# A change to a kernel

A Trainium2 kernel in raw Bass. Each change is traced through the code before it is run; then its result is given, and at the end why.

## The inputs

From the reference program:

~~~python
kernel_name = 'mk_adj_preln_d2_adj_r2_fe60d5'
~~~

The reference program's inputs, by name, type and shape:

~~~text
x: float32 [64, 128, 128]
adj: float32 [128, 128]
L0_gnn_W: float32 [128, 384]
L1_gnn_Wg0: float32 [128, 128]
L1_gnn_bg0: float32 [128]
L1_gnn_Wg1: float32 [128, 128]
L1_gnn_bg1: float32 [128]
L1_gnn_Wih: float32 [4, 512, 128]
L1_gnn_Whh: float32 [4, 512, 128]
L1_gnn_bih: float32 [4, 512]
L1_gnn_bhh: float32 [4, 512]
~~~

## The kernel

This version passes the check below. Parts that the changes do not touch are left out, as marked.

~~~python
from contextlib import ExitStack
import concourse.bass as bass
from concourse import mybir
F32 = mybir.dt.float32
F32R = mybir.dt.float32r
BF16 = mybir.dt.bfloat16
ALU = mybir.AluOpType
ACT = mybir.ActivationFunctionType
AX_X = mybir.AxisListType.X
ds = bass.ds
LN_EPS = 1e-5
MASKED = -1e30
BANK = 512
MAX_SKIP = 4
def gnn_block(
    nc: bass.Bass,
    x: bass.AP,
    adj: bass.AP,
    W_qkv: bass.AP,
    Wg0: bass.AP,
    bg0: bass.AP,
    Wg1: bass.AP,
# ... lines 23 to 28 left out
):
    B, N, D = x.shape
    P = 128
    assert N == P and D == P
    HEADS = 4
    HD = D // HEADS
    SCALE = float(HD) ** -0.5
    GB = BANK // N
    GROUPS = B // GB
    GT = GB * N
    GATES = 4
    BATCHES = {1: 4, 2: 8, 3: 8, 4: 16}
    CHUNKS = {p: B // cb for p, cb in BATCHES.items()}
    LOOPED = {1: 7, 2: 3, 3: 2, 4: 0}
    SLOTS = {1: 2, 2: 4, 3: 6, 4: 4}
    def slots_of(p, t, chunk):
        if p in (2, 3):
            return 2 * t + (t + chunk) % 2, 2 * (t - 1) + (t - 1 + chunk) % 2
        return chunk % SLOTS[p], chunk % SLOTS[p]
    OUT = "out"
    def width(p):
        return BATCHES[p] * (N // p)
    class Item:
        def __init__(self, p, t, chunk, n, par, buf, slots, later, steps, needs, ahead):
            self.needs, self.ahead = needs, ahead
            self.p, self.t, self.chunk, self.n = p, t, chunk, n
            self.par = par
            self.buf = buf
            self.slots = slots
            self.later, self.steps = later, steps
        def moved(self, rounds, items):
            later = sum(1 for i in items if i.t != 0)
            return Item(self.p, self.t, self.chunk + rounds * 2, self.n + rounds * len(items), self.par, self.buf, self.slots,
                        self.later + rounds * later, self.steps + rounds * len(items),
                        self.needs + rounds * self.ahead, self.ahead)
# ... lines 64 to 85 left out
    def straight(p, t, chunk):
        segments.append((1, [made(p, t, chunk)]))
# ... lines 88 to 126 left out
    with ExitStack() as ctx:
        def sb(name, shape, dt=F32):
            return ctx.enter_context(nc.sbuf_tensor(name, shape, dt))
        def sem(name):
            return ctx.enter_context(nc.semaphore(name))
        X = sb("X", [P, B, D])
        H_hi = sb("H_hi", [P, B * N], F32R)
        H_lo = sb("H_lo", [P, B * N], F32R)
        W_hi = sb("W_hi", [P, 2, MAX_SKIP, GATES * P], F32R)
# ... lines 136 to 140 left out
        adjT = sb("adjT", [P, N])
        wqkv = sb("wqkv", [P, 3 * D])
        wg = sb("wg", [P, 2, D])
        bg_rows = sb("bg_rows", [1, 2, D])
        bg_hi = sb("bg_hi", [1, 2, D], F32R)
        bg_lo = sb("bg_lo", [1, 2, D], F32R)
        ones_row = sb("ones_row", [1, P], F32R)
        ones_f = sb("ones_f", [1, P])
        bias_rows = sb("bias_rows", [2 * MAX_SKIP * GATES, P])
        bias_2 = sb("bias_2", [P, 2 * MAX_SKIP * GATES])
        bias = sb("bias", [P, MAX_SKIP * GATES])
# ... lines 152 to 160 left out
        rec = sb("rec", [P, GB * HEADS])
        STATE = max(SLOTS[p] * width(p) for p in range(1, MAX_SKIP + 1))
# ... lines 163 to 165 left out
        at = [0]
        def take(n):
            v = arena[:, at[0]:at[0] + n]
            at[0] += n
            return v
        xn = take(GT).rearrange("p (b d) -> p b d", b=GB)
        xn2 = take(GT).rearrange("p (b d) -> p b d", b=GB)
        hT = take(GT)
        qT = take(GT)
        kT = take(GT)
        v_sb = take(2 * GB * HEADS * (HD + 1)).rearrange("p (s b h d) -> p s b h d", s=2, b=GB, h=HEADS)
        h2T = take(GT)
        h1T = take(GT)
        y_flat = take(GT)
        y_sb = y_flat.rearrange("p (b d) -> p b d", b=GB)
        att = take(GT)
        prob = take(HEADS * GT)
        probT = take(HEADS * GT).rearrange("p (h n) -> p h n", h=HEADS)
        C = MAX_SKIP * GATES
        wst = [X[:, B - 2 * C:B - C, :], X[:, B - C:B, :]]
        EARLY = (B - 2 * C) // GB
        at[0] = 0
# ... lines 188 to 192 left out
        ps = ctx.enter_context(nc.psum_tensor("ps", [P, 8, BANK], F32))
        psS = ps[:, 0:HEADS, :]
        psA = ps[:, 4, :]
        psB = ps[:, 5, :]
        psQ = ps[:, 6, :]
        psK = ps[:, 7, :]
        psO = ps[:, 6:8, :]
        x_loaded = sem("x_loaded")
        w_loaded = sem("w_loaded")
        lstm_w_loaded = sem("lstm_w_loaded")
        bg_loaded = sem("bg_loaded")
        ones_set = sem("ones_set")
        bg_hi_ready = sem("bg_hi_ready")
        bg_ready = sem("bg_ready")
        consts = sem("consts")
        pool_chain = sem("pool_chain")
        wT_done = sem("wT_done")
        w_hi_done = sem("w_hi_done")
        w_lo_done = sem("w_lo_done")
        adjT_done = sem("adjT_done")
        prep_done = sem("prep_done")
# ... lines 214 to 216 left out
        rstd2 = sem("rstd2")
# ... lines 218 to 222 left out
        xnT_done = sem("xnT_done")
        hT_ready = sem("hT_ready")
        q_done = sem("q_done")
        q_ready = sem("q_ready")
        k_done = sem("k_done")
        k_ready = sem("k_ready")
        v_done = sem("v_done")
        v_ready = sem("v_ready")
# ... lines 231 to 234 left out
        probT_done = sem("probT_done")
        probT_ready = sem("probT_ready")
        att_done = sem("att_done")
        rec_ready = sem("rec_ready")
        att_read = sem("att_read")
        x2_ready = sem("x2_ready")
        xn2_ready = sem("xn2_ready")
        xn2T_done = sem("xn2T_done")
        h2T_ready = sem("h2T_ready")
        y1_done = sem("y1_done")
        y1_ready = sem("y1_ready")
        z1_done = sem("z1_done")
        h1T_ready = sem("h1T_ready")
        y2_done = sem("y2_done")
        y2_ready = sem("y2_ready")
        z2_done = sem("z2_done")
        H_hi_ready = sem("H_hi_ready")
        H_ready = sem("H_ready")
# ... lines 253 to 266 left out
        def tokens(T, it):
            p, size = it.p, BATCHES[it.p] * N
            v = T[:, ds(it.chunk * size, size)].rearrange("k (b n) -> k b n", n=N)
            return v[:, :, 0:N // p * p].rearrange("k b (w q) -> k b w q", q=p)[:, :, :, it.t]
        def slot(T, it, before=0):
            w = width(it.p)
            return T[:, it.slots[before] * w:(it.slots[before] + 1) * w]
        OUT_GROUPS = BATCHES[MAX_SKIP] // GB
        class Step:
            def __init__(self, k, at=None):
                at = k if at is None else at
                self.k, self.par, self.at = k, at % 2, at
                self.front, self.mid, self.back = at < GROUPS, 1 <= at <= GROUPS, 2 <= at
                self.next1, self.next2 = at + 1 < GROUPS, at + 2 < GROUPS
                self.prep = at == 1
        def pipeline(eng, iteration):
            iteration(Step(0))
            iteration(Step(1))
            iteration(Step(2))
            iteration(Step(3))
            with eng.Fori(0, (GROUPS - 6) // 2) as r:
                iteration(Step(r * 2 + 4, 4))
                iteration(Step(r * 2 + 5, 5))
            for k in range(GROUPS - 2, GROUPS + 2):
                iteration(Step(k))
        @block.sync
        def _(sp):
            def load(g):
                sp.dma_start(X[:, ds(g * GB, GB), :],
                             x[ds(g * GB, GB), :, :].rearrange("b n d -> n b d")).then_inc(x_loaded, 16)
            load(0)
            sp.dma_start(adj_sb[:], adj).then_inc(w_loaded, 16)
            sp.dma_start(bg_rows[:, 0, :], bg0.rearrange("(a n) -> a n", a=1)).then_inc(bg_loaded, 16)
            sp.dma_start(bg_rows[:, 1, :], bg1.rearrange("(a n) -> a n", a=1)).then_inc(bg_loaded, 16)
            sp.wait_ge(x_loaded, 16)
            load(1)
            sp.dma_start(wst[0], Wih.rearrange("p (c j) i -> j (p c) i", j=P)).then_inc(lstm_w_loaded, 16)
            sp.dma_start(wst[1], Whh.rearrange("p (c j) i -> j (p c) i", j=P)).then_inc(lstm_w_loaded, 16)
            with sp.Fori(2, EARLY) as g:
                sp.wait_ge(x_loaded, g * 16)
                load(g)
            sp.wait_ge(wT_done, 2 * MAX_SKIP)
            with sp.Fori(EARLY, GROUPS) as g:
                sp.wait_ge(x_loaded, g * 16)
                load(g)
            def store(g):
                sp.dma_start(out[ds(g * GB, GB), :, :].rearrange("b n d -> n b d"),
                             X[:, ds(g * GB, GB), :]).then_inc(out_stored, 16)
            with sp.Fori(0, GROUPS - OUT_GROUPS) as g:
                sp.wait_ge(x_added, g + 1)
                store(g)
            with sp.Fori(0, OUT_GROUPS) as g:
                sp.wait_ge(out_ready, g + 1)
                store(g + (GROUPS - OUT_GROUPS))
            sp.wait_ge(out_stored, 16 * GROUPS)
        @block.gpsimd
        def _(pool):
# ... lines 324 to 326 left out
            g_.memset(ident[:], 0.0)
            g_.memset(v_sb[:, :, :, :, HD:HD + 1], 1.0).then_inc(pool_chain, 1)
            pool.wait_ge(pool_chain, 1)
            g_.affine_select(out=ident[:], in_=ident[:], compare_op=ALU.not_equal, fill=1.0, base=0,
                             pattern=[[-1, P]], channel_multiplier=1).then_inc(pool_chain, 1)
            pool.wait_ge(pool_chain, 2)
            g_.tensor_copy(ident_bf[:], ident[:]).then_inc(consts, 1)
            def rsqrt(layer, g, var, ve, done):
                pool.wait_ge(var, g + 1)
                g_.tensor_tensor(veps[:, layer, :], mv[:, layer, :, 1], eps[:], ALU.add).then_inc(ve, 1)
                pool.wait_ge(ve, g + 1)
                g_.tensor_tensor(rstd[:, layer, :], veps[:, layer, :], minus_half[:], ALU.pow).then_inc(done, 1)
            rsqrt(0, 0, var1, veps1, rstd1)
            rsqrt(0, 1, var1, veps1, rstd1)
            def iteration(s):
                if s.next2:
                    rsqrt(0, s.k + 2, var1, veps1, rstd1)
                if s.mid:
                    rsqrt(1, s.k - 1, var2, veps2, rstd2)
# ... lines 346 to 362 left out
        def _(act):
# ... lines 364 to 366 left out
            act.dma_start(bias_rows[C:2 * C, :], bhh.rearrange("p (c j) -> (p c) j", j=P)).then_inc(w_loaded, 16)
            act.dma_start(wg[:, 0, :], Wg0).then_inc(w_loaded, 16)
            act.dma_start(wg[:, 1, :], Wg1).then_inc(w_loaded, 16)
            def exp(s, half):
                act.wait_ge(shifted, s.k * 2 - 1 + half)
                part = prob[:, 2 * half * GT:2 * (half + 1) * GT]
                a_.activation(part, part, ACT.Exp, scale=SCALE).then_inc(exp_ready, 1)
            def read_probT(s, half):
                act.wait_ge(probT_done, s.k * 2 - 1 + half)
                a_.activation(probT[:, 2 * half:2 * half + 2, :], psS[:, 2 * half:2 * half + 2, :], ACT.Copy)\
                    .then_inc(probT_ready, 1)
            act.wait_ge(xnT_done, 1)
            a_.activation(hT[:], psA, ACT.Relu).then_inc(hT_ready, 1)
            def iteration(s):
                k = s.k
                if s.front:
                    act.wait_ge(q_done, k + 1)
                    a_.activation(qT[:], psQ, ACT.Copy).then_inc(q_ready, 1)
                    act.wait_ge(v_done, k + 1)
                    if s.back:
                        act.wait_ge(att_done, k - 1)
                    a_.activation(v_sb[:, s.par, :, :, 0:HD], psA.rearrange("p (b h d) -> p b h d", b=GB, h=HEADS),
                                  ACT.Copy).then_inc(v_ready, 1)
                if s.mid:
                    exp(s, 0)
                if s.front:
                    act.wait_ge(k_done, k + 1)
                    a_.activation(kT[:], psK, ACT.Copy).then_inc(k_ready, 1)
                if s.back:
                    act.wait_ge(xn2T_done, k - 1)
                    a_.activation(h2T[:], psB, ACT.Relu).then_inc(h2T_ready, 1)
                if s.next1:
                    act.wait_ge(xnT_done, k + 2)
                    a_.activation(hT[:], psA, ACT.Relu).then_inc(hT_ready, 1)
                if s.prep:
                    for m in range(2 * MAX_SKIP):
                        act.wait_ge(wT_done, m + 1)
                        a_.activation(W_hi[:, m // MAX_SKIP, m % MAX_SKIP, :], ps[:, 5 + 2 * (m % 2), :], ACT.Copy)\
                            .then_inc(w_hi_done, 1)
                if s.mid:
                    read_probT(s, 0)
                    exp(s, 1)
                if s.back:
                    act.wait_ge(y1_done, k - 1)
                    a_.activation(y_flat, psB, ACT.Copy).then_inc(y1_ready, 1)
                    act.wait_ge(z1_done, k - 1)
                    a_.activation(h1T[:], psA, ACT.Relu).then_inc(h1T_ready, 1)
                if s.mid:
                    read_probT(s, 1)
                if s.back:
                    act.wait_ge(y2_done, k - 1)
                    a_.activation(y_flat, psB, ACT.Copy).then_inc(y2_ready, 1)
                    act.wait_ge(z2_done, k - 1)
                    a_.activation(H_hi[:, ds(k * GT - 2 * GT, GT)], psA, ACT.Relu).then_inc(H_hi_ready, 1)
            pipeline(act, iteration)
            act.wait_ge(H_ready, GROUPS)
            act.wait_ge(att_read, GROUPS)
            act.wait_ge(x2_ready, GROUPS)
            a_.activation(sig_i[:, 0, 0:1], bias[:, 0:1], ACT.Sigmoid).then_inc(gate_acts, 8)
            def tanh(it):
                act.wait_ge(cells, it.steps + (2 + 1))
                act.wait_ge(h_f_ready, it.steps + 1)
                a_.activation(tanh_c[:, it.buf, 0:width(it.p)], slot(cell, it), ACT.Tanh).then_inc(tanhs, 1)
            def gates(it, prev):
                w = width(it.p)
                for j, (gate, func, to) in enumerate(((0, ACT.Sigmoid, sig_i), (2, ACT.Tanh, tanh_g),
# ... lines 433 to 441 left out
                    a_.activation(to[:, it.buf, 0:w], ps[:, 4 * it.par + j, 0:w], func, bias=bias[:, col:col + 1])\
                        .then_inc(gate_acts, 2 if it.t == 0 and j == 1 else 1)
                    if j == 0 and prev and prev.t != OUT:
                        tanh(prev)
            def visit(it, prev):
                if it and it.t != OUT:
                    gates(it, prev)
                elif prev and prev.t != OUT:
                    tanh(prev)
                if it and it.t == OUT and it.chunk < CHUNKS[MAX_SKIP] - 1:
                    for j in range(OUT_GROUPS):
                        act.wait_ge(gate_sums, it.n * 4 + (j + 1))
                        a_.activation(h_out[:, j, :], ps[:, 4 * it.par + j, :], ACT.Copy).then_inc(gate_acts, 1)
            walk(act, visit)
        @block.tensor
        def _(pe):
            mm = nc.tensor.matmul
            def transposed(to, src, n=GB):
                for b in range(n):
                    last = nc.tensor.transpose(to[:, b * P:(b + 1) * P], src[:, b, :], ident[:])
                return last
            pe.wait_ge(consts, 1)
            pe.wait_ge(w_loaded, 16 * 6)
            nc.tensor.transpose(ps[:, 0, 0:P], adj_sb[:], ident[:])
            nc.tensor.transpose(ps[:, 0, P:P + 2 * C], bias_rows[:], ident[0:2 * C, 0:2 * C]).then_inc(adjT_done, 1)
            def graph_linear(layer, hT_in):
                psB3 = psB.rearrange("p (b d) -> p b d", d=D)
                for part in (bg_hi, bg_lo):
                    mm(psB3, ones_row[:], part[:, layer, :].unsqueeze(1).to_broadcast([1, GB, D]),
                       start=part is bg_hi, stop=False)
                for b in range(GB):
                    l = mm(psB[:, b * D:(b + 1) * D], hT_in[:, b * N:(b + 1) * N], wg[:, layer, :],
                           start=False, stop=b == GB - 1)
                return l
            def graph_mix():
                for b in range(GB):
                    l = mm(psA[:, b * N:(b + 1) * N], y_sb[:, b, :], adjT[:], start=True, stop=True)
                return l
            def transpose_prob(s, half):
                pe.wait_ge(exp_ready, s.k * 2 - 1 + half)
                pv = prob.rearrange("p (h b n) -> p h b n", h=HEADS, b=GB)
                for h in (2 * half, 2 * half + 1):
                    l = transposed(psS[:, h, :], pv[:, h, :, :])
                l.then_inc(probT_done, 1)
            def attend(s, half):
                pe.wait_ge(probT_ready, s.k * 2 - 1 + half)
                for b in range(GB):
                    for h in (2 * half, 2 * half + 1):
                        o = (b % 2) * HEADS + h
                        l = mm(psO[:, b // 2, o * (HD + 1):(o + 1) * (HD + 1)], probT[:, h, b * N:(b + 1) * N],
                               v_sb[:, 1 - s.par, b, h, :], start=True, stop=True)
                return l
            def put_mask(heads):
                for h in heads:
                    mm(psS[:, h, :].rearrange("p (b n) -> p b n", n=N), ident_bf[:],
                       mask[:].unsqueeze(1).to_broadcast([P, GB, N]), start=True, stop=False)
            pe.wait_ge(xn_ready, 1)
            transposed(psA, xn).then_inc(xnT_done, 1)
            def iteration(s):
                k = s.k
                if s.front:
                    pe.wait_ge(hT_ready, k + 1)
                    if s.back:
                        pe.wait_ge(att_read, k - 1)
                    mm(psQ, wqkv[:, 0:D], hT[:], start=True, stop=True).then_inc(q_done, 1)
                    if s.at > 2:
                        pe.wait_ge(H_ready, k - 2)
                    for b in range(GB):
                        l = mm(psA[:, b * D:(b + 1) * D], hT[:, b * N:(b + 1) * N], wqkv[:, 2 * D:3 * D],
                               start=True, stop=True)
                    l.then_inc(v_done, 1)
                    mm(psK, wqkv[:, D:2 * D], hT[:], start=True, stop=True).then_inc(k_done, 1)
                if s.back:
                    pe.wait_ge(xn2_ready, k - 1)
                    transposed(psB, xn2).then_inc(xn2T_done, 1)
                if s.next1:
                    pe.wait_ge(xn_ready, k + 2)
                    pe.wait_ge(v_ready, k + 1)
                    transposed(psA, xn).then_inc(xnT_done, 1)
                if s.prep:
                    pe.wait_ge(lstm_w_loaded, 32)
                    pe.wait_ge(k_ready, k + 1)
                    for m in range(2 * MAX_SKIP):
                        if m >= 2:
                            pe.wait_ge(w_lo_done, m - 1)
                        w = wst[m // MAX_SKIP][:, GATES * (m % MAX_SKIP):GATES * (m % MAX_SKIP + 1), :]
                        transposed(ps[:, 5 + 2 * (m % 2), :], w).then_inc(wT_done, 1)
                if s.mid:
                    transpose_prob(s, 0)
                if s.back:
                    pe.wait_ge(h2T_ready, k - 1)
                    if s.at == 2:
                        pe.wait_ge(bg_ready, 1)
                    graph_linear(0, h2T).then_inc(y1_done, 1)
                if s.mid:
                    if s.front:
                        pe.wait_ge(k_ready, k + 1)
                        pe.wait_ge(v_ready, k + 1)
                    if s.prep:
                        pe.wait_ge(w_lo_done, 2 * MAX_SKIP)
                    attend(s, 0)
                if s.back:
                    pe.wait_ge(y1_ready, k - 1)
                    if s.next1:
                        pe.wait_ge(hT_ready, k + 2)
                    elif not s.front:
                        pe.wait_ge(H_ready, k - 2)
                    graph_mix().then_inc(z1_done, 1)
                if s.mid:
                    transpose_prob(s, 1)
                if s.back:
                    pe.wait_ge(h1T_ready, k - 1)
                    graph_linear(1, h1T).then_inc(y2_done, 1)
                if s.front:
                    if not s.mid:
                        pe.wait_ge(prep_done, 1)
                    put_mask((0, 1))
                if s.mid:
                    attend(s, 1).then_inc(att_done, 1)
                if s.back:
                    pe.wait_ge(y2_ready, k - 1)
                    graph_mix().then_inc(z2_done, 1)
                if s.front:
                    put_mask((2, 3))
                    pe.wait_ge(k_ready, k + 1)
                    for b in range(GB):
                        for h in range(HEADS):
# ... lines 569 to 606 left out
        def _(dve):
            v_ = nc.vector
            def moments(layer, g, stats_ready, var):
                for b in range(GB):
                    l = v_.bn_stats(stats[:, layer, b, :], X[:, ds(g * GB + b, 1), :].rearrange("p a d -> p (a d)"))
                l.then_inc(stats_ready, 1)
                dve.wait_ge(stats_ready, g + 1)
                v_.memset(pause[:], 0.0)
                for b in range(GB):
                    l = v_.bn_aggr(mv[:, layer, b, :], stats[:, layer, b, :])
                l.then_inc(var, 1)
            def normalize(layer, g, to, rstd_ready, ready):
                dve.wait_ge(rstd_ready, g + 1)
                for b in range(GB):
                    l = v_.tensor_scalar(to[:, b, :], X[:, ds(g * GB + b, 1), :].rearrange("p a d -> p (a d)"),
                                         mv[:, layer, b, 0:1], rstd[:, layer, b:b + 1], ALU.subtract, ALU.mult)
                l.then_inc(ready, 1)
            dve.wait_ge(x_loaded, 16)
            moments(0, 0, stats1, var1)
            normalize(0, 0, xn, rstd1, xn_ready)
            dve.wait_ge(x_loaded, 32)
            moments(0, 1, stats1, var1)
            dve.wait_ge(xnT_done, 1)
            normalize(0, 1, xn, rstd1, xn_ready)
            v_.memset(ones_f[:], 1.0).then_inc(ones_set, 1)
            dve.wait_ge(adjT_done, 1)
            v_.tensor_scalar(mask[:], adj_sb[:], 0.0, MASKED, ALU.is_equal, ALU.mult)
            v_.tensor_copy(adjT[:], ps[:, 0, 0:P])
            v_.tensor_copy(bias_2[:], ps[:, 0, P:P + 2 * C]).then_inc(prep_done, 1)
            dve.wait_ge(prep_done, 1)
            v_.tensor_tensor(bias[:], bias_2[:, 0:C], bias_2[:, C:2 * C], ALU.add)
            dve.wait_ge(bg_loaded, 32)
            dve.wait_ge(ones_set, 1)
            v_.tensor_copy(ones_row[:], ones_f[:])
            v_.tensor_copy(bg_hi[:], bg_rows[:]).then_inc(bg_hi_ready, 1)
            dve.wait_ge(bg_hi_ready, 1)
            v_.tensor_tensor(bg_lo[:], bg_rows[:], bg_hi[:].bitcast(F32), ALU.subtract).then_inc(bg_ready, 1)
            s3 = psS.rearrange("p h (b n) -> p (h b) n", n=N)
            o4 = psO[:, :, 0:2 * HEADS * (HD + 1)].rearrange("p a (c d) -> p a c d", d=HD + 1)
            r3 = rec[:].rearrange("p (a c) -> p a c", a=2)
            def shift(s, half):
                part = slice(2 * half * GB, 2 * (half + 1) * GB)
                v_.tensor_reduce(rmax[:, part], s3[:, part, :], AX_X, ALU.max).then_inc(max_ready, 1)
                dve.wait_ge(max_ready, s.k * 2 - 1 + half)
                v_.tensor_tensor(prob.rearrange("p (c n) -> p c n", n=N)[:, part, :], s3[:, part, :],
                                 rmax[:, part].unsqueeze(2).to_broadcast([P, 2 * GB, N]), ALU.subtract)\
                    .then_inc(shifted, 1)
            def iteration(s):
                k = s.k
                if s.mid:
                    dve.wait_ge(scores_done, k)
                    shift(s, 0)
                    shift(s, 1)
                if s.prep:
                    for m in range(2 * MAX_SKIP):
                        dve.wait_ge(w_hi_done, m + 1)
                        v_.tensor_tensor(W_lo[:, m // MAX_SKIP, m % MAX_SKIP, :], ps[:, 5 + 2 * (m % 2), :],
                                         W_hi[:, m // MAX_SKIP, m % MAX_SKIP, :].bitcast(F32), ALU.subtract)\
                            .then_inc(w_lo_done, 1)
                if s.next2:
                    dve.wait_ge(x_loaded, k * 16 + 48)
                    moments(0, k + 2, stats1, var1)
                    dve.wait_ge(xnT_done, k + 2)
                    normalize(0, k + 2, xn, rstd1, xn_ready)
                if s.mid:
                    dve.wait_ge(att_done, k)
                    v_.reciprocal(r3, o4[:, :, :, HD]).then_inc(rec_ready, 1)
                    dve.wait_ge(rec_ready, k)
                    v_.tensor_tensor(att.rearrange("p (a c d) -> p a c d", a=2, d=HD), o4[:, :, :, 0:HD],
                                     r3.unsqueeze(3).to_broadcast([P, 2, 2 * HEADS, HD]), ALU.mult).then_inc(att_read, 1)
                    dve.wait_ge(att_read, k)
                    xg = X[:, ds(k * GB - GB, GB), :]
                    v_.tensor_tensor(xg, xg, att.rearrange("p (b d) -> p b d", b=GB), ALU.add).then_inc(x2_ready, 1)
                    dve.wait_ge(x2_ready, k)
                    moments(1, k - 1, stats2, var2)
                if s.back:
                    dve.wait_ge(H_hi_ready, k - 1)
                    at_ = ds(k * GT - 2 * GT, GT)
                    v_.scalar_tensor_tensor(H_lo[:, at_], psA, 0.0, H_hi[:, at_].bitcast(F32),
                                            ALU.max, ALU.subtract).then_inc(H_ready, 1)
                if s.mid:
                    normalize(1, k - 1, xn2, rstd2, xn2_ready)
            pipeline(dve, iteration)
            dve.wait_ge(gate_acts, 8)
            v_.memset(released[:, 0:1], 0.0).then_inc(cells, 2)
            v_.memset(released[:, 1:2], 0.0).then_inc(h_f_ready, 2)
            def cell_part(it):
                w = width(it.p)
                c = slot(cell, it)
                dve.wait_ge(gate_acts, it.n * 4 + (8 + 2 if it.t == 0 else 8 + 3))
                if it.t == 0:
                    v_.tensor_tensor(c, sig_i[:, it.buf, 0:w], tanh_g[:, it.buf, 0:w], ALU.mult).then_inc(cells, 1)
                    return
                v_.tensor_tensor(c, sig_f[:, it.buf, 0:w], slot(cell, it, before=1), ALU.mult).then_inc(fc_ready, 1)
                dve.wait_ge(fc_ready, it.later + 1)
                dve.wait_ge(ig_ready, it.later + 1)
                v_.tensor_tensor(c, c, ig[:, it.buf, 0:w], ALU.add).then_inc(cells, 1)
            def state(it):
                w = width(it.p)
                dve.wait_ge(gate_acts, it.n * 4 + (8 + 4))
                dve.wait_ge(tanhs, it.steps + 1)
                v_.tensor_tensor(h_f[:, it.buf, 0:w], sig_o[:, it.buf, 0:w], tanh_c[:, it.buf, 0:w], ALU.mult)\
                    .then_inc(h_f_ready, 1)
            def split(it):
                h = h_f[:, it.buf, 0:width(it.p)]
                if it.t == it.p - 1:
                    hi, lo = tokens(H_hi, it), tokens(H_lo, it)
                    h = h.rearrange("k (b w) -> k b w", b=BATCHES[it.p])
                else:
                    hi, lo = slot(S_hi, it), slot(S_lo, it)
                dve.wait_ge(h_f_ready, it.steps + (2 + 1))
                v_.tensor_scalar(hi, h, 1.0, None, ALU.mult).then_inc(s_hi_ready, 1)
                dve.wait_ge(s_hi_ready, it.steps + 1)
                v_.tensor_tensor(lo, h, hi.bitcast(F32), ALU.subtract).then_inc(steps, 1)
            def whole(it):
                dve.wait_ge(steps, it.steps + 1)
                for j in range(OUT_GROUPS):
                    g = it.chunk * OUT_GROUPS + j
                    if it.chunk:
                        dve.wait_ge(x_added, g - OUT_GROUPS + 1)
                    at_ = slice(g * GT, (g + 1) * GT)
                    v_.tensor_tensor(h_out[:, j, :], H_hi[:, at_].bitcast(F32), H_lo[:, at_].bitcast(F32), ALU.add)\
                        .then_inc(h_sum, 1)
# ... lines 730 to 749 left out
_INS = ['x', 'adj', 'L0_gnn_W', 'L1_gnn_Wg0', 'L1_gnn_bg0', 'L1_gnn_Wg1', 'L1_gnn_bg1', 'L1_gnn_Wih', 'L1_gnn_Whh',
        'L1_gnn_bih', 'L1_gnn_bhh']
def kernel(**inputs):
# ... lines 753 to 758 left out
    for name in _INS:
        a = _np.ascontiguousarray(inputs[name])
        arrays[f"in_{name}_dram"] = a
        args.append(nc.dram_tensor(f"in_{name}_dram", a.shape, _mybir.dt.from_np(a.dtype), kind="ExternalInput").ap())
    shape = inputs['x'].shape
    args.append(nc.dram_tensor("out_0_dram", shape, _mybir.dt.float32, kind="ExternalOutput").ap())
# ... lines 765 to 768 left out
~~~

## The check

Each version is built for the chip and then run in the instruction-level simulator with its race detector on. The run must end, and the outputs must be finite and agree with the reference within bounds. A version can fail by a data race, a semaphore race, a deadlock, NaN or inf, wrong values, a read of memory that it has not written, or a refusal by the build. The simulator fills memory that was never written with NaN and refuses most reads of bytes that still belong to an earlier tile. The race detector takes semaphore waits and drains, with what follows from them, as order. Queue order serves between TensorE's matmuls and transposes, except in the row-tile case below; on another engine it does not order a compute instruction's write after an earlier compute instruction's read, whatever the distance. It also counts as data races, when nothing orders them, two engines on one PSUM bank and 32-partition quadrant, reads included; two matmuls from different row tiles of one tiling mode into one bank and quadrant; and two Pool instructions in which different Q7 cores both read or both write the same 16 partitions, the cores being counted from each operand's start partition. A wait on an engine's compute instruction covers its earlier compute instructions. Most reads of SBUF or PSUM bytes last written under another tensor's name are refused, padding included.

## Change 1, to the kernel above

~~~diff
--- before.py
+++ after.py
@@ -141,11 +141,12 @@
         adjT = sb("adjT", [P, N])
         wqkv = sb("wqkv", [P, 3 * D])
         wg = sb("wg", [P, 2, D])
-        bg_rows = sb("bg_rows", [1, 2, D])
-        bg_hi = sb("bg_hi", [1, 2, D], F32R)
-        bg_lo = sb("bg_lo", [1, 2, D], F32R)
-        ones_row = sb("ones_row", [1, P], F32R)
-        ones_f = sb("ones_f", [1, P])
+        PART = 32
+        ROWS = 3 * PART
+        bg_rows = sb("bg_rows", [ROWS, 2, D])
+        bg_parts = sb("bg_parts", [ROWS, 2, D], F32R)
+        sums_parts = sb("sums_parts", [ROWS, N], F32R)
+        ones_f = sb("ones_f", [P, ROWS])
         bias_rows = sb("bias_rows", [2 * MAX_SKIP * GATES, P])
         bias_2 = sb("bias_2", [P, 2 * MAX_SKIP * GATES])
         bias = sb("bias", [P, MAX_SKIP * GATES])
@@ -174,10 +175,10 @@
         qT = take(GT)
         kT = take(GT)
         v_sb = take(2 * GB * HEADS * (HD + 1)).rearrange("p (s b h d) -> p s b h d", s=2, b=GB, h=HEADS)
-        h2T = take(GT)
-        h1T = take(GT)
-        y_flat = take(GT)
-        y_sb = y_flat.rearrange("p (b d) -> p b d", b=GB)
+        hn2 = take(GT)
+        u1T = take(GT)
+        h1 = take(GT)
+        u2T = take(GT)
         att = take(GT)
         prob = take(HEADS * GT)
         probT = take(HEADS * GT).rearrange("p (h n) -> p h n", h=HEADS)
@@ -202,7 +203,9 @@
         lstm_w_loaded = sem("lstm_w_loaded")
         bg_loaded = sem("bg_loaded")
         ones_set = sem("ones_set")
-        bg_hi_ready = sem("bg_hi_ready")
+        bg_zeroed = sem("bg_zeroed")
+        sums_done = sem("sums_done")
+        parts_hi = sem("parts_hi")
         bg_ready = sem("bg_ready")
         consts = sem("consts")
         pool_chain = sem("pool_chain")
@@ -239,14 +242,13 @@
         att_read = sem("att_read")
         x2_ready = sem("x2_ready")
         xn2_ready = sem("xn2_ready")
-        xn2T_done = sem("xn2T_done")
-        h2T_ready = sem("h2T_ready")
-        y1_done = sem("y1_done")
-        y1_ready = sem("y1_ready")
+        hn2_ready = sem("hn2_ready")
+        u1_done = sem("u1_done")
+        u1T_ready = sem("u1T_ready")
         z1_done = sem("z1_done")
-        h1T_ready = sem("h1T_ready")
-        y2_done = sem("y2_done")
-        y2_ready = sem("y2_ready")
+        h1_ready = sem("h1_ready")
+        u2_done = sem("u2_done")
+        u2T_ready = sem("u2T_ready")
         z2_done = sem("z2_done")
         H_hi_ready = sem("H_hi_ready")
         H_ready = sem("H_ready")
@@ -277,6 +279,7 @@
                 at = k if at is None else at
                 self.k, self.par, self.at = k, at % 2, at
                 self.front, self.mid, self.back = at < GROUPS, 1 <= at <= GROUPS, 2 <= at
+                self.finish, self.last = 3 <= at, at == GROUPS + 1
                 self.next1, self.next2 = at + 1 < GROUPS, at + 2 < GROUPS
                 self.prep = at == 1
         def pipeline(eng, iteration):
@@ -296,10 +299,12 @@
                              x[ds(g * GB, GB), :, :].rearrange("b n d -> n b d")).then_inc(x_loaded, 16)
             load(0)
             sp.dma_start(adj_sb[:], adj).then_inc(w_loaded, 16)
-            sp.dma_start(bg_rows[:, 0, :], bg0.rearrange("(a n) -> a n", a=1)).then_inc(bg_loaded, 16)
-            sp.dma_start(bg_rows[:, 1, :], bg1.rearrange("(a n) -> a n", a=1)).then_inc(bg_loaded, 16)
             sp.wait_ge(x_loaded, 16)
             load(1)
+            sp.wait_ge(bg_zeroed, 1)
+            for row in range(0, ROWS, PART):
+                sp.dma_start(bg_rows[row:row + 1, 0, :], bg0.rearrange("(a n) -> a n", a=1)).then_inc(bg_loaded, 16)
+                sp.dma_start(bg_rows[row:row + 1, 1, :], bg1.rearrange("(a n) -> a n", a=1)).then_inc(bg_loaded, 16)
             sp.dma_start(wst[0], Wih.rearrange("p (c j) i -> j (p c) i", j=P)).then_inc(lstm_w_loaded, 16)
             sp.dma_start(wst[1], Whh.rearrange("p (c j) i -> j (p c) i", j=P)).then_inc(lstm_w_loaded, 16)
             with sp.Fori(2, EARLY) as g:
@@ -331,6 +336,7 @@
                              pattern=[[-1, P]], channel_multiplier=1).then_inc(pool_chain, 1)
             pool.wait_ge(pool_chain, 2)
             g_.tensor_copy(ident_bf[:], ident[:]).then_inc(consts, 1)
+            g_.memset(bg_rows[:], 0.0).then_inc(bg_zeroed, 1)
             def rsqrt(layer, g, var, ve, done):
                 pool.wait_ge(var, g + 1)
                 g_.tensor_tensor(veps[:, layer, :], mv[:, layer, :, 1], eps[:], ALU.add).then_inc(ve, 1)
@@ -367,60 +373,61 @@
             act.dma_start(bias_rows[C:2 * C, :], bhh.rearrange("p (c j) -> (p c) j", j=P)).then_inc(w_loaded, 16)
             act.dma_start(wg[:, 0, :], Wg0).then_inc(w_loaded, 16)
             act.dma_start(wg[:, 1, :], Wg1).then_inc(w_loaded, 16)
+            def read(to, psum, done, count, ready, func=ACT.Copy):
+                act.wait_ge(done, count)
+                a_.activation(to, psum, func).then_inc(ready, 1)
             def exp(s, half):
                 act.wait_ge(shifted, s.k * 2 - 1 + half)
                 part = prob[:, 2 * half * GT:2 * (half + 1) * GT]
                 a_.activation(part, part, ACT.Exp, scale=SCALE).then_inc(exp_ready, 1)
             def read_probT(s, half):
-                act.wait_ge(probT_done, s.k * 2 - 1 + half)
-                a_.activation(probT[:, 2 * half:2 * half + 2, :], psS[:, 2 * half:2 * half + 2, :], ACT.Copy)\
-                    .then_inc(probT_ready, 1)
-            act.wait_ge(xnT_done, 1)
-            a_.activation(hT[:], psA, ACT.Relu).then_inc(hT_ready, 1)
+                read(probT[:, 2 * half:2 * half + 2, :], psS[:, 2 * half:2 * half + 2, :],
+                     probT_done, s.k * 2 - 1 + half, probT_ready)
+            def read_output(g):
+                read(H_hi[:, ds(g * GT, GT)], psB, z2_done, g + 1, H_hi_ready, ACT.Relu)
+            read(hT[:], psA, xnT_done, 1, hT_ready, ACT.Relu)
             def iteration(s):
                 k = s.k
                 if s.front:
-                    act.wait_ge(q_done, k + 1)
-                    a_.activation(qT[:], psQ, ACT.Copy).then_inc(q_ready, 1)
+                    read(qT[:], psQ, q_done, k + 1, q_ready)
                     act.wait_ge(v_done, k + 1)
                     if s.back:
-                        act.wait_ge(att_done, k - 1)
+                        act.wait_ge(att_done, 2 * k - 2)
                     a_.activation(v_sb[:, s.par, :, :, 0:HD], psA.rearrange("p (b h d) -> p b h d", b=GB, h=HEADS),
                                   ACT.Copy).then_inc(v_ready, 1)
                 if s.mid:
                     exp(s, 0)
-                if s.front:
-                    act.wait_ge(k_done, k + 1)
-                    a_.activation(kT[:], psK, ACT.Copy).then_inc(k_ready, 1)
+                if s.prep:
+                    read(kT[:], psK, k_done, k + 1, k_ready)
                 if s.back:
-                    act.wait_ge(xn2T_done, k - 1)
-                    a_.activation(h2T[:], psB, ACT.Relu).then_inc(h2T_ready, 1)
+                    read(hn2[:], xn2.rearrange("p b d -> p (b d)"), xn2_ready, k - 1, hn2_ready, ACT.Relu)
                 if s.next1:
-                    act.wait_ge(xnT_done, k + 2)
-                    a_.activation(hT[:], psA, ACT.Relu).then_inc(hT_ready, 1)
+                    read(hT[:], psA, xnT_done, k + 2, hT_ready, ACT.Relu)
                 if s.prep:
                     for m in range(2 * MAX_SKIP):
-                        act.wait_ge(wT_done, m + 1)
-                        a_.activation(W_hi[:, m // MAX_SKIP, m % MAX_SKIP, :], ps[:, 5 + 2 * (m % 2), :], ACT.Copy)\
-                            .then_inc(w_hi_done, 1)
+                        read(W_hi[:, m // MAX_SKIP, m % MAX_SKIP, :], ps[:, 5 + 2 * (m % 2), :],
+                             wT_done, m + 1, w_hi_done)
                 if s.mid:
                     read_probT(s, 0)
+                if s.back:
+                    read(u1T[:], psA, u1_done, k - 1, u1T_ready)
+                if s.mid:
                     exp(s, 1)
+                if s.front and not s.prep:
+                    read(kT[:], psK, k_done, k + 1, k_ready)
                 if s.back:
-                    act.wait_ge(y1_done, k - 1)
-                    a_.activation(y_flat, psB, ACT.Copy).then_inc(y1_ready, 1)
-                    act.wait_ge(z1_done, k - 1)
-                    a_.activation(h1T[:], psA, ACT.Relu).then_inc(h1T_ready, 1)
+                    read(h1[:], psA, z1_done, k - 1, h1_ready, ACT.Relu)
+                if s.finish:
+                    read_output(k - 3)
                 if s.mid:
                     read_probT(s, 1)
                 if s.back:
-                    act.wait_ge(y2_done, k - 1)
-                    a_.activation(y_flat, psB, ACT.Copy).then_inc(y2_ready, 1)
-                    act.wait_ge(z2_done, k - 1)
-                    a_.activation(H_hi[:, ds(k * GT - 2 * GT, GT)], psA, ACT.Relu).then_inc(H_hi_ready, 1)
+                    read(u2T[:], psA, u2_done, k - 1, u2T_ready)
+                if s.last:
+                    read_output(k - 2)
             pipeline(act, iteration)
             act.wait_ge(H_ready, GROUPS)
-            act.wait_ge(att_read, GROUPS)
+            act.wait_ge(att_read, 2 * GROUPS)
             act.wait_ge(x2_ready, GROUPS)
             a_.activation(sig_i[:, 0, 0:1], bias[:, 0:1], ACT.Sigmoid).then_inc(gate_acts, 8)
             def tanh(it):
@@ -464,19 +471,27 @@
             pe.wait_ge(w_loaded, 16 * 6)
             nc.tensor.transpose(ps[:, 0, 0:P], adj_sb[:], ident[:])
             nc.tensor.transpose(ps[:, 0, P:P + 2 * C], bias_rows[:], ident[0:2 * C, 0:2 * C]).then_inc(adjT_done, 1)
-            def graph_linear(layer, hT_in):
-                psB3 = psB.rearrange("p (b d) -> p b d", d=D)
-                for part in (bg_hi, bg_lo):
-                    mm(psB3, ones_row[:], part[:, layer, :].unsqueeze(1).to_broadcast([1, GB, D]),
-                       start=part is bg_hi, stop=False)
+            pe.wait_ge(ones_set, 1)
+            pe.wait_ge(prep_done, 1)
+            mm(ps[0:ROWS, 1, 0:N], ones_f[:], adjT[:], start=True, stop=True).then_inc(sums_done, 1)
+            def batches(T):
+                return T.rearrange("p (b n) -> p b n", b=GB)
+            def graph_mix(h):
                 for b in range(GB):
-                    l = mm(psB[:, b * D:(b + 1) * D], hT_in[:, b * N:(b + 1) * N], wg[:, layer, :],
+                    l = mm(psA[:, b * N:(b + 1) * N], h[:, b * D:(b + 1) * D], adjT[:], start=True, stop=True)
+                return l
+            def graph_linear_1():
+                mm(batches(psA), sums_parts[:], bg_parts[:, 0, :].unsqueeze(1).to_broadcast([ROWS, GB, D]),
+                   start=True, stop=False)
+                for b in range(GB):
+                    l = mm(psA[:, b * D:(b + 1) * D], u1T[:, b * N:(b + 1) * N], wg[:, 0, :],
                            start=False, stop=b == GB - 1)
                 return l
-            def graph_mix():
-                for b in range(GB):
-                    l = mm(psA[:, b * N:(b + 1) * N], y_sb[:, b, :], adjT[:], start=True, stop=True)
-                return l
+            def graph_linear_2(g):
+                pe.wait_ge(u2T_ready, g + 1)
+                mm(batches(psB), bg_parts[:, 1, :], sums_parts[:].unsqueeze(1).to_broadcast([ROWS, GB, N]),
+                   start=True, stop=False)
+                mm(psB, wg[:, 1, :], u2T[:], start=False, stop=True).then_inc(z2_done, 1)
             def transpose_prob(s, half):
                 pe.wait_ge(exp_ready, s.k * 2 - 1 + half)
                 pv = prob.rearrange("p (h b n) -> p h b n", h=HEADS, b=GB)
@@ -487,10 +502,10 @@
                 pe.wait_ge(probT_ready, s.k * 2 - 1 + half)
                 for b in range(GB):
                     for h in (2 * half, 2 * half + 1):
-                        o = (b % 2) * HEADS + h
-                        l = mm(psO[:, b // 2, o * (HD + 1):(o + 1) * (HD + 1)], probT[:, h, b * N:(b + 1) * N],
+                        o = b * 2 + h % 2
+                        l = mm(psO[:, half, o * (HD + 1):(o + 1) * (HD + 1)], probT[:, h, b * N:(b + 1) * N],
                                v_sb[:, 1 - s.par, b, h, :], start=True, stop=True)
-                return l
+                l.then_inc(att_done, 1)
             def put_mask(heads):
                 for h in heads:
                     mm(psS[:, h, :].rearrange("p (b n) -> p b n", n=N), ident_bf[:],
@@ -502,18 +517,17 @@
                 if s.front:
                     pe.wait_ge(hT_ready, k + 1)
                     if s.back:
-                        pe.wait_ge(att_read, k - 1)
+                        pe.wait_ge(att_read, 2 * k - 2)
                     mm(psQ, wqkv[:, 0:D], hT[:], start=True, stop=True).then_inc(q_done, 1)
-                    if s.at > 2:
-                        pe.wait_ge(H_ready, k - 2)
                     for b in range(GB):
                         l = mm(psA[:, b * D:(b + 1) * D], hT[:, b * N:(b + 1) * N], wqkv[:, 2 * D:3 * D],
                                start=True, stop=True)
                     l.then_inc(v_done, 1)
                     mm(psK, wqkv[:, D:2 * D], hT[:], start=True, stop=True).then_inc(k_done, 1)
-                if s.back:
-                    pe.wait_ge(xn2_ready, k - 1)
-                    transposed(psB, xn2).then_inc(xn2T_done, 1)
+                if s.finish:
+                    if s.at > 3:
+                        pe.wait_ge(H_ready, k - 3)
+                    graph_linear_2(k - 3)
                 if s.next1:
                     pe.wait_ge(xn_ready, k + 2)
                     pe.wait_ge(v_ready, k + 1)
@@ -529,38 +543,39 @@
                 if s.mid:
                     transpose_prob(s, 0)
                 if s.back:
-                    pe.wait_ge(h2T_ready, k - 1)
-                    if s.at == 2:
-                        pe.wait_ge(bg_ready, 1)
-                    graph_linear(0, h2T).then_inc(y1_done, 1)
+                    pe.wait_ge(hn2_ready, k - 1)
+                    if s.next1:
+                        pe.wait_ge(hT_ready, k + 2)
+                    elif s.front:
+                        pe.wait_ge(v_ready, k + 1)
+                    graph_mix(hn2).then_inc(u1_done, 1)
                 if s.mid:
                     if s.front:
-                        pe.wait_ge(k_ready, k + 1)
-                        pe.wait_ge(v_ready, k + 1)
+                        pe.wait_ge(q_ready, k + 1)
                     if s.prep:
                         pe.wait_ge(w_lo_done, 2 * MAX_SKIP)
                     attend(s, 0)
                 if s.back:
-                    pe.wait_ge(y1_ready, k - 1)
-                    if s.next1:
-                        pe.wait_ge(hT_ready, k + 2)
-                    elif not s.front:
-                        pe.wait_ge(H_ready, k - 2)
-                    graph_mix().then_inc(z1_done, 1)
+                    pe.wait_ge(u1T_ready, k - 1)
+                    if s.at == 2:
+                        pe.wait_ge(bg_ready, 1)
+                    graph_linear_1().then_inc(z1_done, 1)
                 if s.mid:
                     transpose_prob(s, 1)
                 if s.back:
-                    pe.wait_ge(h1T_ready, k - 1)
-                    graph_linear(1, h1T).then_inc(y2_done, 1)
+                    pe.wait_ge(h1_ready, k - 1)
+                    graph_mix(h1).then_inc(u2_done, 1)
                 if s.front:
                     if not s.mid:
-                        pe.wait_ge(prep_done, 1)
+                        pe.wait_ge(bg_ready, 1)
                     put_mask((0, 1))
                 if s.mid:
-                    attend(s, 1).then_inc(att_done, 1)
-                if s.back:
-                    pe.wait_ge(y2_ready, k - 1)
-                    graph_mix().then_inc(z2_done, 1)
+                    if s.front:
+                        pe.wait_ge(k_ready, k + 1)
+                    attend(s, 1)
+                if s.last:
+                    pe.wait_ge(H_ready, k - 2)
+                    graph_linear_2(k - 2)
                 if s.front:
                     put_mask((2, 3))
                     pe.wait_ge(k_ready, k + 1)
@@ -621,6 +636,7 @@
                     l = v_.tensor_scalar(to[:, b, :], X[:, ds(g * GB + b, 1), :].rearrange("p a d -> p (a d)"),
                                          mv[:, layer, b, 0:1], rstd[:, layer, b:b + 1], ALU.subtract, ALU.mult)
                 l.then_inc(ready, 1)
+            v_.memset(ones_f[:], 1.0).then_inc(ones_set, 1)
             dve.wait_ge(x_loaded, 16)
             moments(0, 0, stats1, var1)
             normalize(0, 0, xn, rstd1, xn_ready)
@@ -628,22 +644,25 @@
             moments(0, 1, stats1, var1)
             dve.wait_ge(xnT_done, 1)
             normalize(0, 1, xn, rstd1, xn_ready)
-            v_.memset(ones_f[:], 1.0).then_inc(ones_set, 1)
             dve.wait_ge(adjT_done, 1)
             v_.tensor_scalar(mask[:], adj_sb[:], 0.0, MASKED, ALU.is_equal, ALU.mult)
             v_.tensor_copy(adjT[:], ps[:, 0, 0:P])
             v_.tensor_copy(bias_2[:], ps[:, 0, P:P + 2 * C]).then_inc(prep_done, 1)
             dve.wait_ge(prep_done, 1)
             v_.tensor_tensor(bias[:], bias_2[:, 0:C], bias_2[:, C:2 * C], ALU.add)
-            dve.wait_ge(bg_loaded, 32)
-            dve.wait_ge(ones_set, 1)
-            v_.tensor_copy(ones_row[:], ones_f[:])
-            v_.tensor_copy(bg_hi[:], bg_rows[:]).then_inc(bg_hi_ready, 1)
-            dve.wait_ge(bg_hi_ready, 1)
-            v_.tensor_tensor(bg_lo[:], bg_rows[:], bg_hi[:].bitcast(F32), ALU.subtract).then_inc(bg_ready, 1)
+            dve.wait_ge(sums_done, 1)
+            v_.tensor_copy(sums_parts[:], ps[0:ROWS, 1, 0:N])
+            dve.wait_ge(bg_loaded, 16 * 6)
+            v_.tensor_copy(bg_parts[:], bg_rows[:]).then_inc(parts_hi, 1)
+            dve.wait_ge(parts_hi, 1)
+            mid, end = slice(PART, 2 * PART), slice(2 * PART, ROWS)
+            v_.tensor_tensor(sums_parts[mid, :], ps[mid, 1, 0:N], sums_parts[mid, :].bitcast(F32), ALU.subtract)
+            v_.tensor_tensor(bg_parts[end, :, :], bg_rows[end, :, :], bg_parts[end, :, :].bitcast(F32), ALU.subtract)\
+                .then_inc(bg_ready, 1)
             s3 = psS.rearrange("p h (b n) -> p (h b) n", n=N)
-            o4 = psO[:, :, 0:2 * HEADS * (HD + 1)].rearrange("p a (c d) -> p a c d", d=HD + 1)
-            r3 = rec[:].rearrange("p (a c) -> p a c", a=2)
+            o4 = psO[:, :, 0:2 * GB * (HD + 1)].rearrange("p a (b h d) -> p a b h d", h=2, d=HD + 1)
+            rec4 = rec[:].rearrange("p (a b h) -> p a b h", a=2, h=2)
+            att5 = att.rearrange("p (b a h d) -> p a b h d", a=2, h=2, d=HD)
             def shift(s, half):
                 part = slice(2 * half * GB, 2 * (half + 1) * GB)
                 v_.tensor_reduce(rmax[:, part], s3[:, part, :], AX_X, ALU.max).then_inc(max_ready, 1)
@@ -651,11 +670,25 @@
                 v_.tensor_tensor(prob.rearrange("p (c n) -> p c n", n=N)[:, part, :], s3[:, part, :],
                                  rmax[:, part].unsqueeze(2).to_broadcast([P, 2 * GB, N]), ALU.subtract)\
                     .then_inc(shifted, 1)
+            def over_sums(s, half):
+                dve.wait_ge(att_done, s.k * 2 - 1 + half)
+                v_.reciprocal(rec4[:, half], o4[:, half, :, :, HD]).then_inc(rec_ready, 1)
+                dve.wait_ge(rec_ready, s.k * 2 - 1 + half)
+                v_.tensor_tensor(att5[:, half], o4[:, half, :, :, 0:HD],
+                                 rec4[:, half].unsqueeze(3).to_broadcast([P, GB, 2, HD]), ALU.mult).then_inc(att_read, 1)
+            def output_lo(g):
+                dve.wait_ge(H_hi_ready, g + 1)
+                at_ = ds(g * GT, GT)
+                v_.scalar_tensor_tensor(H_lo[:, at_], psB, 0.0, H_hi[:, at_].bitcast(F32),
+                                        ALU.max, ALU.subtract).then_inc(H_ready, 1)
             def iteration(s):
                 k = s.k
                 if s.mid:
                     dve.wait_ge(scores_done, k)
                     shift(s, 0)
+                if s.back:
+                    normalize(1, k - 2, xn2, rstd2, xn2_ready)
+                if s.mid:
                     shift(s, 1)
                 if s.prep:
                     for m in range(2 * MAX_SKIP):
@@ -669,23 +702,18 @@
                     dve.wait_ge(xnT_done, k + 2)
                     normalize(0, k + 2, xn, rstd1, xn_ready)
                 if s.mid:
-                    dve.wait_ge(att_done, k)
-                    v_.reciprocal(r3, o4[:, :, :, HD]).then_inc(rec_ready, 1)
-                    dve.wait_ge(rec_ready, k)
-                    v_.tensor_tensor(att.rearrange("p (a c d) -> p a c d", a=2, d=HD), o4[:, :, :, 0:HD],
-                                     r3.unsqueeze(3).to_broadcast([P, 2, 2 * HEADS, HD]), ALU.mult).then_inc(att_read, 1)
-                    dve.wait_ge(att_read, k)
+                    over_sums(s, 0)
+                if s.finish:
+                    output_lo(k - 3)
+                if s.mid:
+                    over_sums(s, 1)
+                    dve.wait_ge(att_read, 2 * k)
                     xg = X[:, ds(k * GB - GB, GB), :]
                     v_.tensor_tensor(xg, xg, att.rearrange("p (b d) -> p b d", b=GB), ALU.add).then_inc(x2_ready, 1)
                     dve.wait_ge(x2_ready, k)
                     moments(1, k - 1, stats2, var2)
-                if s.back:
-                    dve.wait_ge(H_hi_ready, k - 1)
-                    at_ = ds(k * GT - 2 * GT, GT)
-                    v_.scalar_tensor_tensor(H_lo[:, at_], psA, 0.0, H_hi[:, at_].bitcast(F32),
-                                            ALU.max, ALU.subtract).then_inc(H_ready, 1)
-                if s.mid:
-                    normalize(1, k - 1, xn2, rstd2, xn2_ready)
+                if s.last:
+                    output_lo(k - 2)
             pipeline(dve, iteration)
             dve.wait_ge(gate_acts, 8)
             v_.memset(released[:, 0:1], 0.0).then_inc(cells, 2)
~~~

### Trace

1. The hunks, in order.
 - Buffers: `bg_rows` grows to [96, 2, D]. `bg_parts` [96, 2, D] F32R and `sums_parts` [96, N] F32R replace `bg_hi`, `bg_lo` and `ones_row`. `ones_f` becomes [P, 96].
 - Arena: `h2T`, `h1T`, `y_flat` become `hn2`, `u1T`, `h1`, `u2T`.
 - Semaphores: `bg_zeroed`, `sums_done`, `parts_hi`, and the hn2/u1/h1/u2 family.
 - `Step`: `finish` and `last`.
 - SP: six one-row bias loads after `bg_zeroed`.
 - Pool: a memset of `bg_rows`.
 - ACT: a `read` helper, `att_done` counted twice per step, final outputs read from psB one step later.
 - PE prologue: waits on `ones_set` and `prep_done`, then a matmul into bank 1.
 - PE graph code: mix first, linear second, psB (bank 5) for the last result.
 - PE `attend`: psO grouped by half, `att_done` per half.
 - PE iteration: reordered waits.
 - DVE prologue: `ones_f` set first, the parts built from bank 1 and `bg_rows`.
 - DVE iteration: `over_sums` per half, `output_lo`, layer-1 `normalize` moved one step later.

2. Space. `bg_rows` and `bg_parts` cost 1 KiB per partition each, as `bg_rows`, `bg_hi` and `bg_lo` did, since fewer partitions still reserve the same bytes. `ones_f` shrinks to 384 bytes and `sums_parts` takes 512. The arena takes one more GT, 2048 bytes. Its declaration is left out, so no total can be formed; growth is small.

3. Algebra of the bias. `mm(ps[0:ROWS, 1, 0:N], ones_f[:], adjT[:])` gives, on each of 96 rows, the sum over m of adj[n, m]. Rows 0..31 of `sums_parts` are high, 32..63 low (`sums_parts[mid]`), 64..95 high. `bg_parts` is high, high, low. Only rows 0, 32 and 64 of `bg_rows` are non-zero. The product is hi·hi + lo·hi + hi·lo. Since adj(hW + b) = (adj h)W + rowsum·b, the values are right. `graph_linear_2` uses `wg[:, 1, :]` as the stationary operand and yields [d', (b n)], the layout H had before.

4. Who writes `bg_rows`? Pool: `g_.memset(bg_rows[:], 0.0).then_inc(bg_zeroed, 1)`. SP: `sp.wait_ge(bg_zeroed, 1)`, then six DMAs of 16 each. DVE: `dve.wait_ge(bg_loaded, 16 * 6)`, the full total, which by the Trainium skill's "DMA: Bandwidth & Descriptors" is the point at which all data has landed. Written before read, closed.

5. PE prologue, traced in issue order. After the two transposes into bank 0 with `adjT_done` +1, PE executes:
 - `pe.wait_ge(ones_set, 1)`
 - `pe.wait_ge(prep_done, 1)`
 - the bank-1 matmul, `sums_done` +1
 - (function definitions only)
 - `pe.wait_ge(xn_ready, 1)`
 - `transposed(psA, xn).then_inc(xnT_done, 1)`
 
 So the first `xnT_done` increment now sits behind `prep_done >= 1`. Before the change, PE waited on `prep_done` only inside iteration 0, at `if not s.mid: pe.wait_ge(prep_done, 1)`, after that transpose.

6. DVE prologue, in issue order.
 - `v_.memset(ones_f[:], 1.0).then_inc(ones_set, 1)`: no wait in front, so `ones_set` = 1.
 - `dve.wait_ge(x_loaded, 16)`, then `moments(0, 0, ...)` and `normalize(0, 0, xn, ...)`, which sets `xn_ready` = 1. Pool's `rsqrt(0, 0, ...)` serves it.
 - `dve.wait_ge(x_loaded, 32)`; SP's `load(1)` needs only `x_loaded` 16, so this passes.
 - `moments(0, 1, stats1, var1)`.
 - `dve.wait_ge(xnT_done, 1)`.
 - `normalize(0, 1, ...)`, then `dve.wait_ge(adjT_done, 1)`, the mask, the `adjT` copy, and the `bias_2` copy with `.then_inc(prep_done, 1)`.

 Question: can `prep_done` reach 1 before `xnT_done` does? Its only printed increment is the `bias_2` copy, and that lies after `dve.wait_ge(xnT_done, 1)` on the same engine.

7. Question: can `xnT_done` reach 1 some other way? Its printed increments are the prologue transpose and the one in `iteration` under `s.next1`, both on PE and both after `pe.wait_ge(prep_done, 1)`. TensorE's reorder window does not help: the Trainium skill's "TensorE: Matmul & The Clock Gate" says only LDWEIGHTS is pulled ahead while matmuls stay in program order, and the semaphore wait stands in front in any case. Values at the stop: `ones_set` 1, `adjT_done` 1, `xn_ready` 1, `prep_done` 0, `xnT_done` 0. PE waits for `prep_done` from DVE, and DVE waits for `xnT_done` from PE. The cycle is closed on every schedule.

8. The other engines at that point. ACT is at `read(hT[:], psA, xnT_done, 1, ...)` and waits for PE. Pool finishes `rsqrt(0, 1, ...)` and later waits for `var1` 3. SP goes on loading, then stops at `sp.wait_ge(wT_done, 2 * MAX_SKIP)`. None of them increments `prep_done` or `xnT_done` in printed code.

9. Does a race occur before the stop? Accesses up to there: PE writes bank 0, and nobody reads it yet. DVE writes `ones_f`, and PE does not reach its read. The `bg_rows` memset and DMAs are ordered by `bg_zeroed`. DVE normalizes into `xn` once only. The Pool memset of `bg_rows` follows a `tensor_copy` on other buffers. Nothing new is unordered there.

10. Is the build likely to object earlier? ScalarE and VectorE access psB, ps[mid, 1] and SBUF, all permitted. `sums_parts[mid]` and `ps[mid, 1]` both start at partition 32, and `bg_parts[end]` with `bg_rows[end]` both at 64, so the two SBUF inputs share a quadrant. The 96-row matmuls start at partition 0 and write at most 512 fp32 columns of one bank. Nothing is refused in the printed lines.

11. Remaining places, briefly. Bank 1 reuse by `put_mask((0, 1))` at step 0 sits behind `pe.wait_ge(bg_ready, 1)`, after DVE's last bank-1 read. `attend` counts are 2k-1 and 2k, which match `over_sums` at `s.k * 2 - 1 + half` and the `2 * k - 2` waits. psB at k > 3 is guarded by `H_ready` k-3. Each holds only if the prologue completes.

12. Weighing. The one certain fault is the PE/DVE cycle in the prologue: `pe.wait_ge(prep_done, 1)` before the first `xn` transpose, against `dve.wait_ge(xnT_done, 1)` before the copy that raises `prep_done`. It depends on no timing and comes before any loop. The left-out lines would have to raise `prep_done` or `xnT_done` elsewhere to break it, and the printed code gives no sign of that. The forecast is a deadlock.

Verdict before the run: it deadlocks (chance of passing: 3 in 100).

### Result

The version deadlocked.

~~~text
DeadlockException: Deadlock detected!
simulate(): machine quiescent with 64 timeline(s) still parked — deadlock:
  core 0 I-1485: parked on SemWait { wait: SyncWait { sync_type: semaphore, id: 115, ant_name: Some("prep_done"), wait_mode: sem_ge_imm, wait_value: Some(1), wait_reg: None }, receive_overhead_ns: 29 }
  core 0 I-183: parked on SemWait { wait: SyncWait { sync_type: semaphore, id: 116, ant_name: Some("var1"), wait_mode: sem_ge_imm, wait_value: Some(3), wait_reg: None }, receive_overhead_ns: 35 }
[cut]
~~~

## Trying a fix

Steps 5 to 7 found this: I-1485 is TensorE at `prep_done` 1, while I-183's `var1` 3 is Pool waiting downstream. The matmul must follow the first `xnT_done`. Separately, dropping `H_ready` left `psA` V-writes unordered after ScalarE's `u2T` read; `u2T_ready` supplies that order.

~~~diff
--- before.py
+++ after.py
@@ -472,7 +472,4 @@
             nc.tensor.transpose(ps[:, 0, 0:P], adj_sb[:], ident[:])
             nc.tensor.transpose(ps[:, 0, P:P + 2 * C], bias_rows[:], ident[0:2 * C, 0:2 * C]).then_inc(adjT_done, 1)
-            pe.wait_ge(ones_set, 1)
-            pe.wait_ge(prep_done, 1)
-            mm(ps[0:ROWS, 1, 0:N], ones_f[:], adjT[:], start=True, stop=True).then_inc(sums_done, 1)
             def batches(T):
                 return T.rearrange("p (b n) -> p b n", b=GB)
@@ -513,4 +510,7 @@
             pe.wait_ge(xn_ready, 1)
             transposed(psA, xn).then_inc(xnT_done, 1)
+            pe.wait_ge(ones_set, 1)
+            pe.wait_ge(prep_done, 1)
+            mm(ps[0:ROWS, 1, 0:N], ones_f[:], adjT[:], start=True, stop=True).then_inc(sums_done, 1)
             def iteration(s):
                 k = s.k
@@ -520,4 +520,6 @@
                         pe.wait_ge(att_read, 2 * k - 2)
                     mm(psQ, wqkv[:, 0:D], hT[:], start=True, stop=True).then_inc(q_done, 1)
+                    if s.at > 2:
+                        pe.wait_ge(u2T_ready, k - 2)
                     for b in range(GB):
                         l = mm(psA[:, b * D:(b + 1) * D], hT[:, b * N:(b + 1) * N], wqkv[:, 2 * D:3 * D],
~~~

The first transpose now raises `xnT_done` without waiting for `prep_done`, so VectorE can pass, raise `prep_done` and later receive `sums_done`. At step k the new wait asks for `u2T_ready` k - 2, which ScalarE reaches at step k - 1 from work TensorE has already issued, so no new cycle appears. What remains is a fault in the left-out lines or in the numerical bounds. Passing is likely. Chance of passing: 80 in 100.

The patched version passed the check.

The run confirms that the prologue completes and the outputs agree; the patched version was not run on a chip. The patch cures the cycle and keeps the new graph code. The `u2T_ready` hunk had no run of its own, so that race is read from the code, not proven. That reading also rests on the left-out end of TensorE's `iteration`, within lines 569 to 606, having no wait that follows the `u2T` read. In front steps from step 3 on, the same wait in `graph_linear_2` is now redundant.

## Why change 1 failed

Each engine meets its waits in program order, so two increments that each lie behind a wait for the other can never happen, unless some other instruction raises one of the two semaphores. Before the change the only printed PE wait on `prep_done` was in iteration 0, after the first transpose of `xn`.

These waits are in the program itself, so a chip would hang too. The Trainium skill's "Debugging Trainium Hangs" names unsatisfiable semaphore waits as a cause of hangs.

The trace in hindsight. The forecast was right. Steps 5 to 7 decided it: the new `prep_done` wait before the first `xnT_done` increment, then DVE's reverse order.

The parked waits confirm step 8 on Pool ("later waits for `var1` 3") and the stop on `prep_done`. That the simulator was reached settles step 10's doubt about a refusal. Step 12 leaned on left-out lines not raising `prep_done`; the result bears that out.

Step 11 was thin: it never tested psA between ACT's `read(u2T[:], psA, ...)` and the next step's V matmul. There `hT_ready` k+1 comes earlier on ACT, and `att_read` does not follow that read.

To carry over. When a change adds a wait to an engine's program, find the instructions that raise that semaphore to the awaited count and list the waits before them on their own engines. If one of those waits needs, directly or through other engines, an increment that the new wait now precedes, and no other increment can meet it, the engines in that cycle stop for ever.
